# Completion wait among the Pool engine's set-up instructions in a raw-semaphore fp32r hi/lo non-local attention kernel

A Trainium2 kernel in raw Bass, reviewed for correctness before it was run.

## The reference

~~~python
import numpy as np
import jax
import jax.numpy as jnp
def _softmax(x, axis=-1):
    return jax.nn.softmax(x, axis=axis)
def _gelu(x):
    return jax.nn.gelu(x, approximate=True)
def _silu(x):
    return jax.nn.silu(x)
def _sigmoid(x):
    return jax.nn.sigmoid(x)
def _layernorm(x, axis=-1, eps=1e-05):
    m = jnp.mean(x, axis=axis, keepdims=True)
    v = jnp.var(x, axis=axis, keepdims=True)
    return (x - m) / jnp.sqrt(v + eps)
def _scatter_add(tgt, idx, src, axis=0):
    return tgt.at[idx].add(src)
def _segment_sum(src, seg, n):
    return jax.ops.segment_sum(src, seg, n)
kernel_name = 'mk_conv_seq_d1_conv_nchw512_r2_c1aab3'
def setup_inputs(seed: int=0):
    np.random.seed(seed)
    _w = jnp.asarray
    def _rec_inputs():
        import jax
        import jax.numpy as jnp
        _gk = jax.random.key(seed)
        x = 7.22e-05 + 1 * jax.random.normal(jax.random.fold_in(_gk, 1), (4, 256, 32, 32), jnp.float32)
        return x
    x = _rec_inputs()
    def _L0_conv_setup():
        import jax, jax.numpy as jnp
        import numpy as np
        C = 256
        CQK = C // 8
        key = jax.random.key(seed)
        ks = jax.random.split(key, 7)
        s = 0.02
        x = jax.random.normal(ks[0], (4, C, 32, 32), dtype=jnp.float32)
        Wq = jax.random.normal(ks[1], (CQK, C), dtype=jnp.float32) * s
        bq = jnp.zeros((CQK,), dtype=jnp.float32)
        Wk = jax.random.normal(ks[2], (CQK, C), dtype=jnp.float32) * s
        bk = jnp.zeros((CQK,), dtype=jnp.float32)
        Wv = jax.random.normal(ks[3], (C, C), dtype=jnp.float32) * s
        bv = jnp.zeros((C,), dtype=jnp.float32)
        return {'x': x, 'Wq': Wq, 'bq': bq, 'Wk': Wk, 'bk': bk, 'Wv': Wv, 'bv': bv}
    _L0_conv_all = _L0_conv_setup()
    _L0_conv_in = {k: v for k, v in _L0_conv_all.items() if k in ('Wq', 'bq', 'Wk', 'bk', 'Wv', 'bv')}
    del _L0_conv_all
    return {'x': x, 'L0_conv_Wq': _L0_conv_in['Wq'], 'L0_conv_bq': _L0_conv_in['bq'], 'L0_conv_Wk': _L0_conv_in['Wk'], 'L0_conv_bk': _L0_conv_in['bk'], 'L0_conv_Wv': _L0_conv_in['Wv'], 'L0_conv_bv': _L0_conv_in['bv']}
def reference(x, L0_conv_Wq, L0_conv_bq, L0_conv_Wk, L0_conv_bk, L0_conv_Wv, L0_conv_bv):
    import jax
    import jax.numpy as jnp
    def _L0_conv_ref(x, Wq, bq, Wk, bk, Wv, bv):
        import jax, jax.numpy as jnp
        import numpy as np
        C = 256
        CQK = C // 8
        B, Cc, W, H = x.shape
        N = W * H
        xf = x.reshape(B, Cc, N)
        q = jnp.einsum('oc,bcn->bon', Wq, xf) + bq[None, :, None]
        k = jnp.einsum('oc,bcn->bon', Wk, xf) + bk[None, :, None]
        v = jnp.einsum('oc,bcn->bon', Wv, xf) + bv[None, :, None]
        scores = jnp.einsum('bqi,bqj->bij', q, k)
        attn = jax.nn.softmax(scores, axis=-1)
        out = jnp.einsum('bcj,bij->bci', v, attn)
        return out.reshape(B, Cc, W, H) + x
    def _gn(v, G=32, eps=1e-05):
        B_, C_, H_, W_ = v.shape
        g = v.reshape(B_, G, C_ // G, H_, W_)
        m = jnp.mean(g, axis=(2, 3, 4), keepdims=True)
        s = jnp.var(g, axis=(2, 3, 4), keepdims=True)
        return ((g - m) / jnp.sqrt(s + eps)).reshape(v.shape)
    def _ln_c(v, eps=1e-06):
        m = jnp.mean(v, axis=1, keepdims=True)
        s = jnp.var(v, axis=1, keepdims=True)
        return (v - m) / jnp.sqrt(s + eps)
    def _ln_t(v, eps=1e-05):
        m = jnp.mean(v, axis=-1, keepdims=True)
        s = jnp.var(v, axis=-1, keepdims=True)
        return (v - m) / jnp.sqrt(s + eps)
    def _to_tokens(v):
        B_, C_, H_, W_ = v.shape
        return v.reshape(B_, C_, H_ * W_).transpose(0, 2, 1)
    def _from_tokens(t, like):
        B_, C_, H_, W_ = like.shape
        return t.transpose(0, 2, 1).reshape(B_, C_, H_, W_)
    x = _L0_conv_ref(x, L0_conv_Wq, L0_conv_bq, L0_conv_Wk, L0_conv_bk, L0_conv_Wv, L0_conv_bv)
    return x
_drawn_inputs = setup_inputs
def setup_inputs(seed=0):
    import zlib
    import numpy as np
    out = dict(_drawn_inputs(seed))
    spreads = {'L0_conv_bq': (0.0, 0.8), 'L0_conv_bk': (0.0, 0.8), 'L0_conv_bv': (0.0, 0.1)}
    factors = {'L0_conv_Wq': 4.268, 'L0_conv_Wk': 4.042, 'L0_conv_Wv': 3.241}
    for name, (base, spread) in spreads.items():
        noise = np.random.default_rng([zlib.crc32(name.encode()), seed]).standard_normal(out[name].shape)
        drawn = base * np.exp(spread * noise) if base else spread * noise
        out[name] = jnp.asarray(drawn.astype(out[name].dtype))
    for name, factor in factors.items():
        out[name] = (out[name] * factor).astype(out[name].dtype)
    return out
~~~

## The kernel before

This version failed with a data race:

~~~text
RaceCondition: Serialization hazard (Pool instruction with Q7 core 0 writing SBUF partitions 96-111 then Pool instruction with Q7 core 6 writing SBUF partitions 96-111): the earlier instruction is Pool instruction #9 and engine Pool is only synchronized with Pool instructions through #8 when the current instruction issues; two Q7 cores both reading, or both writing, the same 16 SBUF partitions at the same time can corrupt data and hang the Pool engine (seen on trn2 hardware). Make the Pool engine wait for the earlier instruction's completion before it issues the current one.
Earlier instruction:
I-199 :  PL Memset wait:S[eye_cut]>=1 out=[dt.float32@k_b_set+98304:[[1024, 2], [1, 1024]]] mode=Const constant=1065353216  update:S[ones_put]++1
Current instruction:
I-201 :  PL TensorCopy wait:S[wqk_cut]>=1 out=[dt.float32r@wqk_pair_set:[[256, 128], [128, 2], [1, 64]]] in=[dt.float32@wqk_hi_set:[[256, 128], [64, 4], [1, 32]]]  update:S[pair_made]++1
~~~

~~~python
from contextlib import ExitStack
import concourse.bass as bass
from concourse import mybir
def nonlocal_attention(nc, x, small, wv_t, out):
    fp32 = mybir.dt.float32
    fp32r = mybir.dt.float32r
    ALU = mybir.AluOpType
    ACT = mybir.ActivationFunctionType
    AX = mybir.AxisListType
    P = 128
    BATCH, C, N = x.shape
    CQK = C // 8
    CT = C // P
    HALF = N // 2
    QUARTER = N // 4
    JT = N // P
    TH = JT // 2
    VT = HALF // C
    PER = 2 * JT
    TILES = BATCH * PER
    RING = 8
    AHEAD = 2
    SHIFT = 3 * CQK
    K_A = SHIFT
    K_B = SHIFT + 2
    DMA = 16
    HI, LO = 0, 1
    SQUARE = 32
    def cut_by_act(n):
        return n % PER in ((0, 1, 6, 8, 9, 11) if n < PER else (0, 6, 8, 9, 11))
    def split_by_pool(n):
        return n % PER in (0, 9, 11, 13)
    S, QK, V = "scores", "project q, k", "project v"
    FRONT = {0: (S, 6, 0), 1: (S, 7, 0), 2: (QK, 0, 1), 3: (QK, 1, 1), 5: (V, 0, 1),
             6: (S, 0, 1), 7: (S, 1, 1), 8: (S, 2, 1), 9: (S, 3, 1), 11: (S, 4, 1),
             13: (S, 5, 1), 15: (V, 1, 1)}
    SLOT = {item[:2]: (n + 1) % 2 for n, item in enumerate(FRONT.values())}
    FIRST_FRONT = FRONT | {0: (S, 5, 0), 1: (S, 6, 0), 2: (S, 7, 0), 3: (QK, 0, 1), 4: (QK, 1, 1)}
    CUT_X = (4, 5, 6, 13)
    SPLIT_X = {5: (0, 1), 14: (2, 3)}
    x_v = x.rearrange("b (t p) n -> b p t n", p=P)
    out_v = out.rearrange("b (t p) n -> b p t n", p=P)
    ctx = ExitStack()
    with ctx:
        def sb(name, shape, dt=fp32):
            return ctx.enter_context(nc.sbuf_tensor(name, shape, dt))
        def sem(name):
            return ctx.enter_context(nc.semaphore(name))
        x_sb = sb("x_sb", [P, BATCH, CT, N])
        x_hi = sb("x_hi", [P, 2, CT, N], fp32r)
        x_lo = sb("x_lo", [P, 2, CT, N], fp32r)
        small_sb = sb("small_sb", [P, CT * P + 2 + CT])
        wqk = small_sb[:, 0:CT * P].rearrange("p (c m) -> p c m", m=P)
        bias = small_sb[:, CT * P:CT * P + 2]
        bv_sb = small_sb[:, CT * P + 2:CT * P + 2 + CT]
        wqk_hi = sb("wqk_hi", [P, CT, P], fp32r)
        wqk_lo = sb("wqk_lo", [P, CT, P], fp32r)
        wqk_pair = sb("wqk_pair", [P, CT, P], fp32r)
        qk_rest = sb("qk_rest", [P, N])
        wv = sb("wv", [P, CT, C])
        wv_hi = sb("wv_hi", [P, CT, C], fp32r)
        wv_lo = sb("wv_lo", [P, CT, C], fp32r)
        idle = sb("idle", [P, HALF], mybir.dt.bfloat16)
        eye = sb("eye", [P, P])
        eye_r = sb("eye_r", [P, P], fp32r)
        qk_parts = sb("qk_parts", [P, N], fp32r)
        q_a = sb("q_a", [P, N], fp32r)
        k_a = sb("k_a", [P, N], fp32r)
        q_b = sb("q_b", [P, N], fp32r)
        k_b = sb("k_b", [P, N], fp32r)
        v_hi = sb("v_hi", [P, 2, JT, C], fp32r)
        v_lo = sb("v_lo", [P, 2, JT, C], fp32r)
        dump = sb("dump", [P, 2, N])
        negmax = sb("negmax", [P, JT])
        rowsum = sb("rowsum", [P, JT])
        logsum = sb("logsum", [P, JT])
        shift = sb("shift", [P, JT])
        shift_parts = sb("shift_parts", [P, JT, SQUARE], fp32r)
        shift_rows = sb("shift_rows", [P, 2, P])
        w_full = sb("w_full", [P, RING, HALF])
        w_hi = sb("w_hi", [P, RING, HALF], fp32r)
        w_lo = sb("w_lo", [P, RING, HALF], fp32r)
        acc = ctx.enter_context(nc.psum_tensor("acc", [P, CT, HALF], fp32))
        st = ctx.enter_context(nc.psum_tensor("st", [P, 2, HALF], fp32))
        slot = [ctx.enter_context(nc.psum_tensor(f"slot{i}", [P, N], fp32)) for i in range(2)]
        x0_in = [sem(f"x0_in{i}") for i in range(3)]
        x1_in = sem("x1_in")
        x_in = sem("x_in")
        small_in = sem("small_in")
        wv_in = sem("wv_in")
        idle_made = sem("idle_made")
        eye_made = sem("eye_made")
        eye_cut = sem("eye_cut")
        ones_put = sem("ones_put")
        wqk_cut = sem("wqk_cut")
        wqk_split = sem("wqk_split")
        pair_made = sem("pair_made")
        wv_cut = sem("wv_cut")
        wv_split = sem("wv_split")
        x0_cut = sem("x0_cut")
        x0_split = sem("x0_split")
        x1_cut = sem("x1_cut")
        x1_split = sem("x1_split")
        x_cut = sem("x_cut")
        x_split = sem("x_split")
        k_hi_put = sem("k_hi_put")
        k_lo_put = sem("k_lo_put")
        q_hi_put = sem("q_hi_put")
        q_lo_put = sem("q_lo_put")
        q_dup_put = sem("q_dup_put")
        qk_ready = sem("qk_ready")
        qk_cut_done = sem("qk_cut_done")
        qk_rested = sem("qk_rested")
        qk_split = sem("qk_split")
        qa_in = [sem("qa_in0"), sem("qa_in1")]
        ka_in = [sem("ka_in0"), sem("ka_in1")]
        qb_in = [sem("qb_in0"), sem("qb_in1")]
        q_dup_in = [sem("q_dup_in0"), sem("q_dup_in1")]
        k_dup_in = [sem("k_dup_in0"), sem("k_dup_in1")]
        kb_in = [sem("kb_in0"), sem("kb_in1")]
        scores_ready = sem("scores_ready")
        negmax_ready = sem("negmax_ready")
        rowsum_ready = sem("rowsum_ready")
        logsum_ready = sem("logsum_ready")
        shift_full = sem("shift_full")
        shift_cut = sem("shift_cut")
        shift_ready = sem("shift_ready")
        zeros_put = sem("zeros_put")
        row_ready = sem("row_ready")
        row_put = sem("row_put")
        shift_turned = sem("shift_turned")
        row_in = [sem("row_in0"), sem("row_in1")]
        v_ready = sem("v_ready")
        v_cut = sem("v_cut")
        v_split = sem("v_split")
        st_ready = sem("st_ready")
        exp_done = sem("exp_done")
        w_cut_act = sem("w_cut_act")
        w_cut_dve = sem("w_cut_dve")
        w_split_pool = sem("w_split_pool")
        w_split_dve = sem("w_split_dve")
        av_done = sem("av_done")
        acc0_ready = sem("acc0_ready")
        acc_read = sem("acc_read")
        out_sent = [sem("out_sent0"), sem("out_sent1")]
        def cols(h):
            return slice(h * HALF, (h + 1) * HALF)
        def quarter(i):
            return slice(i * QUARTER, (i + 1) * QUARTER)
        def piece(i):
            return i // 2, cols(i % 2)
        Q_PARTS = (quarter(0), quarter(1), cols(1))
        def q_home(i):
            return qk_home(0, i // 2)[2 * CQK:3 * CQK, quarter(i) if i < 2 else cols(0)]
        def front(b, s):
            what, k, image = (FRONT if b else FIRST_FRONT).get(s, (None, 0, 0))
            return (what, k, image) if b + image < BATCH else (None, 0, 0)
        def flat(banks):
            return banks[:, :, :].rearrange("p i n -> p (i n)")
        FIRST_HOME = {0: flat(acc), 1: flat(st), 2: slot[0][:, :], 3: flat(acc),
                      4: slot[1][:, :], 5: slot[0][:, :], 6: slot[1][:, :], 7: slot[0][:, :]}
        FIRST_V = (slot[1][:, cols(1)], st[:, 1, :], slot[0][:, cols(0)], slot[0][:, cols(1)])
        def s_home(b, t):
            return FIRST_HOME[t] if b == 0 else slot[SLOT[S, t]][:, :]
        def v_home(b, i):
            return FIRST_V[i] if b == 0 else slot[SLOT[V, i // 2]][:, cols(i % 2)]
        def qk_home(b, h):
            return slot[SLOT[QK, h] if b else h][:, 0:HALF]
        def blocks(engine, dst, row, src_row, h, done):
            engine.dma_start(dst[row * CQK:(row + 1) * CQK, cols(h)].bitcast(fp32),
                             qk_parts[src_row * CQK:(src_row + 1) * CQK, cols(h)].bitcast(fp32)).then_inc(done, DMA)
        CUT_COUNT, SPLIT_COUNT = [], []
        for n in range(TILES):
            CUT_COUNT.append(sum(cut_by_act(m) == cut_by_act(n) for m in range(n + 1)))
            SPLIT_COUNT.append(sum(split_by_pool(m) == split_by_pool(n) for m in range(n + 1)))
        def wait_w_cut(engine, n):
            engine.wait_ge(w_cut_act if cut_by_act(n) else w_cut_dve, CUT_COUNT[n])
        def wait_w_split(engine, n):
            engine.wait_ge(w_split_pool if split_by_pool(n) else w_split_dve, SPLIT_COUNT[n])
        def wait_ring(engine, n):
            if n >= RING:
                engine.wait_ge(av_done, n - RING + 1)
        def rows_in(b, h):
            return 2 * DMA * (b if h == 0 else b + 1)
        block = ctx.enter_context(nc.Block())
        @block.sync
        def _(sp):
            sp.dma_start(x_sb[:, 0, 0, :], x_v[0, :, 0, :]).then_inc(x0_in[0], DMA)
            for h in range(2):
                sp.dma_start(x_sb[:, 0, 1, cols(h)], x_v[0, :, 1, cols(h)]).then_inc(x0_in[1 + h], DMA)
            sp.dma_start(wv[:, :, :], wv_t).then_inc(wv_in, DMA)
            sp.dma_start(x_sb[:, 1, :, :], x_v[1]).then_inc(x1_in, DMA)
            def first_stacks(b):
                sp.wait_ge(scores_ready, JT * b)
                for h in range(2):
                    sp.wait_ge(kb_in[h], DMA * b)
                    sp.wait_ge(qb_in[h], DMA * b)
                for h in range(2):
                    sp.wait_ge(qk_cut_done, 2 * (b - 1) + h + 1)
                    blocks(sp, k_a, 0, 0, h, ka_in[h])
                    blocks(sp, q_a, 0, 1, h, qa_in[h])
                for h in range(2):
                    sp.wait_ge(qk_split, 2 * (b - 1) + h + 1)
                    blocks(sp, k_a, 1, 2, h, ka_in[h])
                    blocks(sp, q_a, 2, 3, h, qa_in[h])
            def second_stack(dst, src, h, done):
                sp.dma_start(dst[0:SHIFT, cols(h)].bitcast(fp32), src[0:SHIFT, cols(h)].bitcast(fp32)).then_inc(done, DMA)
            for h in range(2):
                sp.wait_ge(k_lo_put, h + 1)
                sp.wait_ge(k_hi_put, h + 1)
                second_stack(k_b, k_a, h, kb_in[h])
                sp.wait_ge(q_lo_put, h + 2)
                sp.wait_ge(q_dup_put, h + 2)
                second_stack(q_b, q_a, h, qb_in[h])
            for b in range(2, BATCH):
                sp.dma_start(x_sb[:, b, :, :], x_v[b]).then_inc(x_in, DMA)
                sp.wait_ge(x_in, DMA * (b - 1))
            def send(b, h):
                sp.wait_ge(acc_read, 2 * (2 * b + h) + 2)
                sp.dma_start(out_v[b, :, :, cols(h)], x_sb[:, b, :, cols(h)]).then_inc(out_sent[h], DMA)
            for b in range(BATCH - 1):
                first_stacks(b + 1)
                sp.wait_ge(st_ready, PER * b + JT)
                sp.wait_ge(qa_in[0], 2 * DMA * (b + 1))
                sp.wait_ge(q_dup_in[0], DMA * (b + 1))
                second_stack(q_b, q_a, 0, qb_in[0])
                send(b, 0)
                sp.wait_ge(st_ready, PER * b + JT + TH)
                sp.wait_ge(ka_in[0], 2 * DMA * (b + 1))
                sp.wait_ge(k_dup_in[0], DMA * (b + 1))
                second_stack(k_b, k_a, 0, kb_in[0])
                sp.wait_ge(st_ready, PER * b + PER)
                sp.wait_ge(ka_in[1], 2 * DMA * (b + 1))
                sp.wait_ge(k_dup_in[1], DMA * (b + 1))
                second_stack(k_b, k_a, 1, kb_in[1])
                sp.wait_ge(qa_in[1], 2 * DMA * (b + 1))
                sp.wait_ge(q_dup_in[1], DMA * (b + 1))
                second_stack(q_b, q_a, 1, qb_in[1])
                send(b, 1)
            send(BATCH - 1, 0)
            for c in range(CT):
                sp.wait_ge(acc_read, 4 * BATCH - 1 + c)
                sp.dma_start(out_v[BATCH - 1, :, c, cols(1)], x_sb[:, BATCH - 1, c, cols(1)]).then_inc(out_sent[1], DMA)
            for h in range(2):
                sp.wait_ge(out_sent[h], DMA * (BATCH + h))
        @block.gpsimd
        def _(pool):
            nc.gpsimd.memset(eye[:, :], 0.0).then_inc(eye_made, 1)
            pool.wait_ge(eye_made, 1)
            nc.gpsimd.affine_select(out=eye[:, :], in_=eye[:, :], compare_op=ALU.not_equal, fill=1.0,
                                    base=0, pattern=[[-1, P]], channel_multiplier=1).then_inc(eye_made, 1)
            pool.wait_ge(eye_made, 2)
            nc.gpsimd.tensor_copy(eye_r[:, :], eye[:, :]).then_inc(eye_cut, 1)
            pool.wait_ge(eye_cut, 1)
            nc.gpsimd.memset(k_b[SHIFT:K_B, :].bitcast(fp32), 1.0).then_inc(ones_put, 1)
            def put_q_dup(i):
                pool.wait_ge(q_hi_put, i + 1)
                nc.gpsimd.tensor_copy(q_a[0:CQK, Q_PARTS[i]],
                                      q_a[2 * CQK:3 * CQK, Q_PARTS[i]].bitcast(fp32)).then_inc(q_dup_put, 1)
            def second_blocks(b, h):
                pool.wait_ge(scores_ready, JT * b)
                pool.wait_ge(kb_in[h], DMA * b)
                pool.wait_ge(qb_in[h], DMA * b)
                pool.wait_ge(qk_cut_done, 2 * (b - 1) + h + 1)
                blocks(pool, k_a, 2, 0, h, k_dup_in[h])
                blocks(pool, q_a, 1, 1, h, q_dup_in[h])
            def split_w(n):
                if not split_by_pool(n):
                    return
                pool.wait_ge(exp_done, n + 1)
                wait_w_cut(pool, n)
                wait_ring(pool, n)
                r = n % RING
                nc.gpsimd.tensor_tensor(w_lo[:, r, :], w_full[:, r, :],
                                        w_hi[:, r, :].bitcast(fp32), ALU.subtract).then_inc(w_split_pool, 1)
            def prepare_x1(i):
                if i == 0:
                    pool.wait_ge(x1_in, DMA)
                nc.gpsimd.tensor_copy(x_hi[:, 1, :, quarter(i)], x_sb[:, 1, :, quarter(i)]).then_inc(x1_cut, 1)
                pool.wait_ge(x1_cut, i + 1)
                nc.gpsimd.tensor_tensor(x_lo[:, 1, :, quarter(i)], x_sb[:, 1, :, quarter(i)],
                                        x_hi[:, 1, :, quarter(i)].bitcast(fp32), ALU.subtract).then_inc(x1_split, 1)
            for half, (parts, made) in enumerate(((wqk_hi, wqk_cut), (wqk_lo, wqk_split))):
                pool.wait_ge(made, 1)
                nc.gpsimd.tensor_copy(
                    wqk_pair[:, :, half * 2 * CQK:(half + 1) * 2 * CQK].rearrange("p c (g r) -> p c g r", g=2),
                    parts[:, :, :].bitcast(fp32).rearrange("p c (g d r) -> p c g d r", g=2, d=2)[:, :, :, 0, :],
                ).then_inc(pair_made, 1)
            pool.wait_ge(pair_made, 2)
            for i in range(3):
                put_q_dup(i)
            pool.wait_ge(q_dup_put, 3)
            prepare_x1(0)
            pool.wait_ge(x1_split, 1)
            for i in range(1, 3):
                prepare_x1(i)
            pool.wait_ge(shift_ready, 1)
            prepare_x1(3)
            for n in range(TILES):
                if n % PER == JT and n // PER + 1 < BATCH:
                    for h in range(2):
                        second_blocks(n // PER + 1, h)
                split_w(n)
        @block.scalar
        def _(act):
            act.dma_start(small_sb[:, :], small).then_inc(small_in, DMA)
            act.preload_act_table_set("natural_log_exp_and_others")
            for i in range(4):
                c, part = piece(i)
                act.wait_ge(x0_in[max(0, i - 1)], DMA)
                nc.scalar.activation(x_hi[:, 0, c, part], x_sb[:, 0, c, part], ACT.Copy).then_inc(x0_cut, 1)
            def cut_qk(b, h):
                act.wait_ge(qk_ready, 2 * b + h + 1)
                act.wait_ge(qb_in[h], DMA * b)
                act.wait_ge(kb_in[h], DMA * b)
                nc.scalar.activation(qk_parts[0:2 * CQK, cols(h)], qk_home(b, h)[0:2 * CQK, :],
                                     ACT.Identity, bias=bias[0:2 * CQK, 1:2]).then_inc(qk_cut_done, 1)
            def sum_exp(b, t):
                act.wait_ge(negmax_ready, JT * b + t + 1)
                if b == 0 and t in (2, 3):
                    act.wait_ge(rowsum_ready, t - 1)
                nc.scalar.activation(dump[:, t % 2, :], s_home(b, t), ACT.Exp,
                                     bias=negmax[:, t:t + 1], accum_out=rowsum[:, t:t + 1]).then_inc(rowsum_ready, 1)
            def log_sums(b, h):
                act.wait_ge(rowsum_ready, JT * b + TH * h + TH)
                nc.scalar.activation(logsum[:, TH * h:TH * h + TH], rowsum[:, TH * h:TH * h + TH],
                                     ACT.Ln).then_inc(logsum_ready, 1)
            def put_first_rows():
                act.wait_ge(row_ready, 1)
                nc.scalar.activation(q_b[SHIFT:K_B, cols(0)], st[0:2, 0, :], ACT.Copy).then_inc(row_put, 1)
            def send_rows(b, h):
                act.wait_ge(shift_turned, 2 * b + h)
                if b:
                    act.wait_ge(st_ready, PER * (b - 1) + JT * h + JT)
                for part in (HI, LO):
                    act.dma_start(q_b[SHIFT + part:SHIFT + part + 1, cols(h)].bitcast(fp32).rearrange("o (q n) -> o q n", n=P),
                                  shift_rows[part:P:SQUARE, h, :]).then_inc(row_in[h], DMA)
            def first_cut_v(i):
                act.wait_ge(v_ready, i + 1)
                nc.scalar.activation(v_hi[:, 0, VT * i:VT * i + VT, :],
                                     v_home(0, i).rearrange("p (j c) -> p j c", c=C), ACT.Copy).then_inc(v_cut, 1)
            def cut_v(b, i):
                act.wait_ge(v_ready, 4 * b + i + 1)
                if b > 1:
                    act.wait_ge(av_done, PER * (b - 1))
                nc.scalar.activation(v_hi[:, b % 2, VT * i:VT * i + VT, :],
                                     v_home(b, i).rearrange("p (j c) -> p j c", c=C), ACT.Copy).then_inc(v_cut, 1)
            def exp(n):
                r, j = n % RING, n % JT
                act.wait_ge(st_ready, n + 1)
                if cut_by_act(n):
                    wait_ring(act, n)
                    nc.scalar.activation(w_hi[:, r, :], st[:, j % 2, :], ACT.Exp).then_inc(w_cut_act, 1)
                if n >= RING:
                    wait_w_split(act, n - RING)
                nc.scalar.activation(w_full[:, r, :], st[:, j % 2, :], ACT.Exp).then_inc(exp_done, 1)
            def cut_x(b, i):
                if i == 0:
                    act.wait_ge(x_in, DMA * (b - 1))
                    act.wait_ge(v_ready, 4 * (b - 1))
                nc.scalar.activation(x_hi[:, b % 2, :, quarter(i)], x_sb[:, b, :, quarter(i)],
                                     ACT.Copy).then_inc(x_cut, 1)
            def put_k_hi(h):
                act.wait_ge(qk_ready, h + 1)
                nc.scalar.activation(k_a[0:2 * CQK, cols(h)], qk_home(0, h)[0:2 * CQK, :],
                                     ACT.Identity, bias=bias[0:2 * CQK, 0:1]).then_inc(k_hi_put, 1)
            def put_q_hi(i):
                act.wait_ge(qk_ready, i // 2 + 1)
                nc.scalar.activation(q_a[2 * CQK:3 * CQK, Q_PARTS[i]], q_home(i),
                                     ACT.Identity, bias=bias[2 * CQK:3 * CQK, 0:1]).then_inc(q_hi_put, 1)
            act.wait_ge(wv_in, DMA)
            nc.scalar.activation(wv_hi[:, :, :], wv[:, :, :], ACT.Copy).then_inc(wv_cut, 1)
            act.wait_ge(small_in, DMA)
            put_k_hi(0)
            put_q_hi(0)
            put_k_hi(1)
            put_q_hi(1)
            put_q_hi(2)
            first_cut_v(0)
            for t in range(TH):
                sum_exp(0, t)
            log_sums(0, 0)
            first_cut_v(1)
            first_cut_v(2)
            put_first_rows()
            exp(0)
            first_cut_v(3)
            exp(1)
            def turn(b):
                for s in range(PER):
                    if PER * b + s + AHEAD < TILES:
                        exp(PER * b + s + AHEAD)
                    if b == 0 and s == 0:
                        sum_exp(0, TH)
                    before, t, image = front(b, s - 2)
                    if before == S and t % TH == TH - 1:
                        send_rows(b + image, t // TH)
                    if s in CUT_X and b + 2 < BATCH:
                        cut_x(b + 2, CUT_X.index(s))
                    what, t, image = front(b, s - 1)
                    if what == S:
                        sum_exp(b + image, t)
                        if t % TH == TH - 1:
                            log_sums(b + image, t // TH)
                    what, k, image = front(b, s)
                    if what == QK:
                        cut_qk(b + 1, k)
                    if what == V:
                        for i in (2 * k, 2 * k + 1):
                            cut_v(b + 1, i)
            for b in range(BATCH):
                turn(b)
        @block.vector
        def _(dve):
            nc.vector.memset(idle[:, :], 0.0).then_inc(idle_made, 1)
            nc.vector.memset(shift_parts[:, :, :].bitcast(fp32), 0.0).then_inc(zeros_put, 1)
            dve.wait_ge(small_in, DMA)
            nc.vector.tensor_copy(wqk_hi[:, :, :], wqk[:, :, :]).then_inc(wqk_cut, 1)
            dve.wait_ge(wqk_cut, 1)
            nc.vector.tensor_tensor(wqk_lo[:, :, :], wqk[:, :, :], wqk_hi[:, :, :].bitcast(fp32),
                                    ALU.subtract).then_inc(wqk_split, 1)
            for i in range(4):
                c, part = piece(i)
                dve.wait_ge(x0_cut, i + 1)
                nc.vector.tensor_tensor(x_lo[:, 0, c, part], x_sb[:, 0, c, part],
                                        x_hi[:, 0, c, part].bitcast(fp32), ALU.subtract).then_inc(x0_split, 1)
            def split_x(b, i):
                dve.wait_ge(x_cut, 4 * (b - 2) + i + 1)
                nc.vector.tensor_tensor(x_lo[:, b % 2, :, quarter(i)], x_sb[:, b, :, quarter(i)],
                                        x_hi[:, b % 2, :, quarter(i)].bitcast(fp32), ALU.subtract).then_inc(x_split, 1)
            def put_k_lo(h):
                dve.wait_ge(k_hi_put, h + 1)
                nc.vector.scalar_tensor_tensor(
                    out=k_a[2 * CQK:3 * CQK, cols(h)], in0=qk_home(0, h)[0:CQK, :], scalar=bias[0:CQK, 0:1],
                    in1=k_a[0:CQK, cols(h)].bitcast(fp32), op0=ALU.add, op1=ALU.subtract).then_inc(k_lo_put, 1)
            def put_q_lo(i):
                dve.wait_ge(q_hi_put, i + 1)
                nc.vector.scalar_tensor_tensor(
                    out=q_a[CQK:2 * CQK, Q_PARTS[i]], in0=q_home(i), scalar=bias[2 * CQK:3 * CQK, 0:1],
                    in1=q_a[2 * CQK:3 * CQK, Q_PARTS[i]].bitcast(fp32),
                    op0=ALU.add, op1=ALU.subtract).then_inc(q_lo_put, 1)
            def split_qk(b, h):
                dve.wait_ge(qk_cut_done, 2 * (b - 1) + h + 1)
                nc.vector.scalar_tensor_tensor(
                    out=qk_rest[2 * CQK:P, cols(h)], in0=qk_home(b, h)[0:2 * CQK, :],
                    scalar=bias[0:2 * CQK, 1:2], in1=qk_parts[0:2 * CQK, cols(h)].bitcast(fp32),
                    op0=ALU.add, op1=ALU.subtract).then_inc(qk_rested, 1)
            def add_rest(b, h):
                dve.wait_ge(qk_rested, 2 * (b - 1) + h + 1)
                nc.vector.tensor_tensor(qk_parts[2 * CQK:P, cols(h)], qk_home(b, h)[2 * CQK:P, :],
                                        qk_rest[2 * CQK:P, cols(h)], ALU.add).then_inc(qk_split, 1)
            def row_max(b, t):
                dve.wait_ge(scores_ready, JT * b + t + 1)
                nc.vector.tensor_reduce(out=negmax[:, t:t + 1], in_=s_home(b, t),
                                        op=ALU.max, axis=AX.X, negate=True).then_inc(negmax_ready, 1)
            def shifts(b, h):
                part = slice(TH * h, TH * h + TH)
                if b == 0 and h == 0:
                    dve.wait_ge(zeros_put, 1)
                if b == 1 and h == 0:
                    dve.wait_ge(row_ready, 1)
                dve.wait_ge(logsum_ready, 2 * b + h + 1)
                nc.vector.tensor_tensor(shift[:, part], negmax[:, part], logsum[:, part],
                                        ALU.subtract).then_inc(shift_full, 1)
                dve.wait_ge(shift_full, 2 * b + h + 1)
                nc.vector.tensor_copy(shift_parts[:, part, HI], shift[:, part]).then_inc(shift_cut, 1)
                dve.wait_ge(shift_cut, 2 * b + h + 1)
                nc.vector.tensor_tensor(shift_parts[:, part, LO], shift[:, part],
                                        shift_parts[:, part, HI].bitcast(fp32), ALU.subtract).then_inc(shift_ready, 1)
            def turn_shifts(b, h):
                dve.wait_ge(shift_ready, 2 * b + h + 1)
                if b:
                    dve.wait_ge(row_in[h], rows_in(b - 1, h))
                nc.vector.transpose(shift_rows[:, h, :].rearrange("p (r t) -> p t r", t=TH),
                                    shift_parts[:, TH * h:TH * h + TH, :].bitcast(fp32)).then_inc(shift_turned, 1)
            def split_v(b, i):
                dve.wait_ge(v_cut, 4 * b + i + 1)
                nc.vector.tensor_tensor(v_lo[:, b % 2, VT * i:VT * i + VT, :],
                                        v_home(b, i).rearrange("p (j c) -> p j c", c=C),
                                        v_hi[:, b % 2, VT * i:VT * i + VT, :].bitcast(fp32), ALU.subtract).then_inc(v_split, 1)
            def cut_w(n):
                if cut_by_act(n):
                    return
                r = n % RING
                dve.wait_ge(exp_done, n + 1)
                wait_ring(dve, n)
                nc.vector.tensor_copy(w_hi[:, r, :], w_full[:, r, :]).then_inc(w_cut_dve, 1)
            def split_w(n):
                if split_by_pool(n):
                    return
                r = n % RING
                dve.wait_ge(exp_done, n + 1)
                wait_w_cut(dve, n)
                wait_ring(dve, n)
                nc.vector.tensor_tensor(w_lo[:, r, :], w_full[:, r, :],
                                        w_hi[:, r, :].bitcast(fp32), ALU.subtract).then_inc(w_split_dve, 1)
            def finish(b, h, c):
                if c == 0:
                    dve.wait_ge(acc0_ready, 2 * b + h + 1)
                else:
                    dve.wait_ge(av_done, PER * b + JT * h + JT)
                nc.vector.scalar_tensor_tensor(out=x_sb[:, b, c, cols(h)], in0=acc[:, c, :], scalar=bv_sb[:, c:c + 1],
                                               in1=x_sb[:, b, c, cols(h)], op0=ALU.add, op1=ALU.add).then_inc(acc_read, 1)
            dve.wait_ge(wv_cut, 1)
            nc.vector.tensor_tensor(wv_lo[:, :, :], wv[:, :, :], wv_hi[:, :, :].bitcast(fp32),
                                    ALU.subtract).then_inc(wv_split, 1)
            put_k_lo(0)
            put_q_lo(0)
            put_k_lo(1)
            put_q_lo(1)
            for t in range(TH):
                row_max(0, t)
            put_q_lo(2)
            split_v(0, 0)
            shifts(0, 0)
            split_v(0, 1)
            split_v(0, 2)
            row_max(0, TH)
            split_v(0, 3)
            for n in range(AHEAD):
                cut_w(n)
                split_w(n)
            def turn(b):
                for s in range(PER):
                    n = PER * b + s + AHEAD
                    what, k, image = front(b, s - 1)
                    before, t, its = front(b, s - 2)
                    if before == S and t % TH == TH - 1:
                        shifts(b + its, t // TH)
                        turn_shifts(b + its, t // TH)
                    if s % JT == JT - 1:
                        for c in range(CT):
                            finish(b, s // JT, c)
                    if n < TILES:
                        cut_w(n)
                    if what == QK:
                        split_qk(b + 1, k)
                    if n < TILES:
                        split_w(n)
                    if what == QK:
                        add_rest(b + 1, k)
                    if s in SPLIT_X and b + 2 < BATCH:
                        for i in SPLIT_X[s]:
                            split_x(b + 2, i)
                    if what == V:
                        for i in (2 * k, 2 * k + 1):
                            split_v(b + 1, i)
                    what, k, image = front(b, s)
                    if what == S:
                        row_max(b + image, k)
                    if s == PER - 1 and b + 1 < BATCH:
                        for i in (2, 3):
                            split_v(b + 1, i)
            for b in range(BATCH):
                turn(b)
        @block.tensor
        def _(pe):
            def group(dst, terms):
                for i, (lhs, rhs) in enumerate(terms):
                    last = nc.tensor.matmul(dst, lhs, rhs, start=(i == 0), stop=(i == len(terms) - 1))
                return last
            def project_qk(b, h):
                if b == 1:
                    pe.wait_ge(x1_split, 2 * h + 2)
                else:
                    pe.wait_ge(x_split, 4 * (b - 2) + 2 * h + 2)
                pe.wait_ge(rowsum_ready, JT * b - 1 + h)
                pe.wait_ge(pair_made, 2)
                def both_halves(c):
                    return nc.tensor.matmul(qk_home(b, h), wqk_pair[:, c, :], x_hi[:, b % 2, c, cols(h)],
                                            start=(c == 0), stop=(c == CT - 1))
                both_halves(0)
                for c in range(CT):
                    nc.tensor.matmul(qk_home(b, h)[0:2 * CQK, :], wqk_pair[:, c, 0:2 * CQK],
                                     x_lo[:, b % 2, c, cols(h)], start=False, stop=False)
                both_halves(CT - 1).then_inc(qk_ready, 1)
            def first_project_qk(i):
                c, part = piece(i)
                dst = qk_home(0, i % 2)
                if i == 0:
                    pe.wait_ge(wqk_cut, 1)
                pe.wait_ge(x0_cut, i + 1)
                nc.tensor.matmul(dst, wqk_hi[:, c, :], x_hi[:, 0, c, part], start=(c == 0), stop=False)
                if i == 0:
                    pe.wait_ge(wqk_split, 1)
                nc.tensor.matmul(dst, wqk_lo[:, c, :], x_hi[:, 0, c, part], start=False, stop=False)
                pe.wait_ge(x0_split, i + 1)
                last = nc.tensor.matmul(dst, wqk_hi[:, c, :], x_lo[:, 0, c, part], start=False, stop=(c == CT - 1))
                if c == CT - 1:
                    last.then_inc(qk_ready, 1)
            def pixels(b, t):
                if b == 0 and t < TH:
                    return q_a[0:K_A, t * P:(t + 1) * P]
                return q_a[0:K_A, cols(t // TH)].rearrange("p (n t) -> p t n", t=TH)[:, t % TH]
            def scores(b, t):
                if t == 0:
                    pe.wait_ge(qa_in[0], 2 * DMA * b)
                    pe.wait_ge(q_dup_in[0], DMA * b)
                    for h in range(2):
                        pe.wait_ge(ka_in[h], 2 * DMA * b)
                        pe.wait_ge(k_dup_in[h], DMA * b)
                if t == 1:
                    pe.wait_ge(v_split, 4 * b + 2)
                elif t == 7:
                    pe.wait_ge(v_split, 4 * b + 4)
                elif t:
                    pe.wait_ge(rowsum_ready, JT * b + t - (0 if t == 6 else 1))
                if t == TH:
                    pe.wait_ge(qa_in[1], 2 * DMA * b)
                    pe.wait_ge(q_dup_in[1], DMA * b)
                for h in range(2):
                    last = nc.tensor.matmul(s_home(b, t)[:, cols(h)], pixels(b, t),
                                            k_a[0:K_A, cols(h)], start=True, stop=True)
                last.then_inc(scores_ready, 1)
            def first_scores(t):
                if t == 2:
                    pe.wait_ge(q_dup_put, 2)
                    pe.wait_ge(q_lo_put, 2)
                elif t == 3:
                    pe.wait_ge(rowsum_ready, 1)
                elif t == TH:
                    pe.wait_ge(q_dup_put, 3)
                    pe.wait_ge(q_lo_put, 3)
                    pe.wait_ge(v_split, 1)
                elif t == TH + 1:
                    pe.wait_ge(v_split, 4)
                elif t > TH + 1:
                    pe.wait_ge(rowsum_ready, t - 1)
                for h in range(2):
                    if t == 0:
                        pe.wait_ge(k_lo_put, h + 1)
                    if t == 0 and h == 0:
                        pe.wait_ge(q_lo_put, 1)
                        pe.wait_ge(q_dup_put, 1)
                    last = nc.tensor.matmul(s_home(0, t)[:, cols(h)], pixels(0, t),
                                            k_a[0:K_A, cols(h)], start=True, stop=True)
                last.then_inc(scores_ready, 1)
            def v_tile(b, t):
                px = slice(t * P, (t + 1) * P)
                terms = [(xs[:, b % 2, c, px], w[:, c, :]) for c in range(CT)
                         for xs, w in ((x_hi, wv_hi), (x_hi, wv_lo), (x_lo, wv_hi))]
                last = group(v_home(b, t // VT)[:, t % VT * C:(t % VT + 1) * C], terms)
                if t % VT == VT - 1:
                    last.then_inc(v_ready, 1)
            def project_v(b, g):
                if g == 0:
                    pe.wait_ge(qk_split, 2 * b - 1)
                else:
                    pe.wait_ge(rowsum_ready, JT * b + 5)
                for t in range(TH * g, TH * g + TH):
                    v_tile(b, t)
            def first_rows():
                pe.wait_ge(shift_ready, 1)
                pe.wait_ge(eye_cut, 1)
                pe.wait_ge(ones_put, 1)
                for t in range(TH):
                    last = nc.tensor.matmul(st[0:2, 0, t * P:(t + 1) * P], shift_parts[:, t, 0:2],
                                            eye_r[:, :], start=True, stop=True)
                last.then_inc(row_ready, 1)
            def scores_t(n):
                b, h, j = n // PER, n % PER // JT, n % JT
                if n >= 2:
                    pe.wait_ge(exp_done, n - 1)
                if j == 0:
                    if b == 0 and h == 0:
                        pe.wait_ge(row_put, 1)
                    else:
                        pe.wait_ge(row_in[h], rows_in(b, h))
                    pe.wait_ge(qb_in[h], DMA * (b + 1))
                    if h == 0:
                        pe.wait_ge(kb_in[0], DMA * (b + 1))
                if j == TH and h == 0:
                    pe.wait_ge(kb_in[1], DMA * (b + 1))
                nc.tensor.matmul(st[:, j % 2, :], k_b[0:K_B, j * P:(j + 1) * P], q_b[0:K_B, cols(h)],
                                 start=True, stop=True).then_inc(st_ready, 1)
            def weigh_v(b, h, j):
                n = PER * b + JT * h + j
                r = j % RING
                if h == 0 and j % VT == 0:
                    pe.wait_ge(v_split, 4 * b + 1 + j // VT)
                wait_w_cut(pe, n)
                for c in range(CT):
                    ch = slice(c * P, (c + 1) * P)
                    if j == 0 and n:
                        pe.wait_ge(acc_read, 2 * (2 * b + h) + c - 1)
                    for v in (v_hi, v_lo):
                        nc.tensor.matmul(acc[:, c, :], v[:, b % 2, j, ch], w_hi[:, r, :],
                                         start=(j == 0 and v is v_hi), stop=False)
                    if j == JT - 1 and c == 0:
                        wait_w_split(pe, n)
                        nc.tensor.matmul(acc[:, c, :], v_hi[:, b % 2, j, ch], w_lo[:, r, :],
                                         start=False, stop=True).then_inc(acc0_ready, 1)
                wait_w_split(pe, n)
                for c in range(1 if j == JT - 1 else 0, CT):
                    last = nc.tensor.matmul(acc[:, c, :], v_hi[:, b % 2, j, c * P:(c + 1) * P], w_lo[:, r, :],
                                            start=False, stop=(j == JT - 1))
                last.then_inc(av_done, 1)
            def keep_busy(count, n):
                for i in range(count):
                    nc.tensor.matmul(st[:, 0, 0:n], idle[:, 0:P], idle[:, 0:n], start=True, stop=True)
            pe.wait_ge(idle_made, 1)
            keep_busy(18, QUARTER)
            for i in range(4):
                first_project_qk(i)
            pe.wait_ge(wv_split, 1)
            v_tile(0, 0)
            v_tile(0, 1)
            for t in range(TH):
                first_scores(t)
            pe.wait_ge(rowsum_ready, 2)
            v_tile(0, 2)
            v_tile(0, 3)
            pe.wait_ge(rowsum_ready, 3)
            v_tile(0, 4)
            v_tile(0, 5)
            first_rows()
            first_scores(TH)
            scores_t(0)
            v_tile(0, 6)
            v_tile(0, 7)
            pe.wait_ge(v_split, 2)
            scores_t(1)
            def turn(b):
                for s in range(PER):
                    if PER * b + s + AHEAD < TILES:
                        scores_t(PER * b + s + AHEAD)
                    what, k, image = front(b, s)
                    weigh_v(b, s // JT, s % JT)
                    if what == S:
                        if b + image:
                            scores(b + image, k)
                        else:
                            first_scores(k)
                    elif what == QK:
                        project_qk(b + 1, k)
                    elif what == V:
                        project_v(b + 1, k)
            for b in range(BATCH):
                turn(b)
_OUT = (4, 256, 32, 32)
def kernel(x, L0_conv_Wq, L0_conv_bq, L0_conv_Wk, L0_conv_bk, L0_conv_Wv, L0_conv_bv):
    import numpy as np
    import concourse.bacc as bacc
    from concourse.bass_utils import run_bass_kernel_spmd
    x, wq, bq, wk, bk, wv, bv = (np.asarray(a) for a in (
        x, L0_conv_Wq, L0_conv_bq, L0_conv_Wk, L0_conv_bk, L0_conv_Wv, L0_conv_bv))
    images, channels = x.shape[:2]
    def by_partition(w):
        return np.concatenate(np.split(w.T, channels // 128), axis=1)
    arrays = {
        "x": np.ascontiguousarray(x.reshape(images, channels, -1)),
        "small": np.ascontiguousarray(np.concatenate([
            by_partition(np.concatenate([wk, wk, wq, wq], axis=0)),
            np.stack([np.concatenate([bk, bk, bq, bq]), np.concatenate([bk, bq, bk, bq])], axis=1),
            bv.reshape(-1, 128).T], axis=1)),
        "wv_t": np.ascontiguousarray(by_partition(wv)).reshape(128, -1, channels),
    }
    nc = bacc.Bacc("TRN2", target_bir_lowering=False, num_devices=1)
    args = [nc.dram_tensor(n, a.shape, mybir.dt.from_np(a.dtype), kind="ExternalInput").ap() for n, a in arrays.items()]
    out = nc.dram_tensor("out", arrays["x"].shape, mybir.dt.float32, kind="ExternalOutput").ap()
    nonlocal_attention(nc, *args, out)
    r = run_bass_kernel_spmd(nc, [arrays], core_ids=[0])
    return r.results[0]["out"].reshape(x.shape)
~~~

## The change

The kernel computes non-local attention over four images. It splits every operand into fp32r high and low parts, and folds minus the row maximum minus the log of the row sum into two extra contraction rows, so that one `Exp` yields finished attention weights. The Pool engine prepares the identity, the ones rows of `k_b`, the paired q/k weights, the duplicate q block and the second image's split. The change makes Pool wait for the ones rows to be written before it issues its next instruction, so that two Q7 cores never write the same partitions at once.

~~~diff
--- before.py
+++ after.py
@@ -252,8 +252,9 @@
             pool.wait_ge(eye_made, 2)
             nc.gpsimd.tensor_copy(eye_r[:, :], eye[:, :]).then_inc(eye_cut, 1)
             pool.wait_ge(eye_cut, 1)
             nc.gpsimd.memset(k_b[SHIFT:K_B, :].bitcast(fp32), 1.0).then_inc(ones_put, 1)
+            pool.wait_ge(ones_put, 1)
             def put_q_dup(i):
                 pool.wait_ge(q_hi_put, i + 1)
                 nc.gpsimd.tensor_copy(q_a[0:CQK, Q_PARTS[i]],
                                       q_a[2 * CQK:3 * CQK, Q_PARTS[i]].bitcast(fp32)).then_inc(q_dup_put, 1)
~~~

## The check

The check is the build for the chip, then a run in the instruction-level simulator with its race detector on. The run must end, and the outputs must be finite and agree with the reference within bounds. The ways it can end:

A. it passes
B. a data race: two accesses to the same memory (SBUF, PSUM or DRAM) that nothing orders, a PSUM bank conflict among them
C. a semaphore race: a wait that different increments can meet, or an increment or clear that is not ordered with a wait and can change what the wait sees
D. deadlock or hang: instructions wait on each other for ever, whether the build finds the cycle, the simulator stops, or the run times out
E. NaN or inf turns up in an output or on the way
F. wrong values: finite, but they differ from the reference by more than the check allows
G. a read of memory that was never written or still holds another tile's data, or an access out of bounds
H. the build refuses the kernel: no space, an operand or instruction that the hardware rules do not allow, or a check of the builder such as low-precision accumulation
I. the chip stops the program with an error

## The review, before the run

**The reported hazard.** `memset(k_b[SHIFT:K_B, :])` starts at partition 96, and the tool message shows core 0 serving it. The next Pool instruction, the `wqk_pair` copy, covers 128 partitions, so core 6 writes 96-111. The Trainium skill's "GPSIMD Engine Reference" says consecutive Pool instructions do not hold the cores back from each other. `pool.wait_ge(ones_put, 1)` now stands between them. `ones_put` has one increment, so the wait can be met and cannot hang. PE's own `wait_ge(ones_put, 1)` is unaffected.

**Remaining Pool order.**
- `eye` memset, `affine_select`, `eye_r` copy and ones memset are each fenced (`eye_made` 1 and 2, `eye_cut` 1).
- The two `wqk_pair` copies use the same core for the same partitions.
- `put_q_dup` reads 64-95 and writes 0-31 with an offset mapping. It is fenced by `pair_made` 2 before and `q_dup_put` 3 after. The three copies share cores.
- `prepare_x1` and `split_w` cover 128 partitions. RAW inside `prepare_x1` is fenced by `x1_cut`.

**PSUM slots.** The steady sequence alternates slots.
- S6 waits rowsum 8b+6; S7 waits `v_split` 4b+4.
- The next image's QK0 and QK1 wait rowsum 8b+7 and 8b+8.
- V0 waits `qk_split`; S0 is covered through `ka_in[1]`; S1 waits `v_split` 4b+2; V1 waits rowsum 8b+5.
- In the prologue, `acc`, `st` and both slots are each released by a rowsum, `v_split`, `q_lo_put` or `row_put` wait before reuse.
- `st` banks: `exp_done >= n-1`. `acc`: `acc_read` 2(2b+h)+c-1. Safe.

**Ring of 8.** `w_full` waits for the split of n-8. `w_hi` and `w_lo` wait `av_done` n-7. The CUT and SPLIT counts are per producer, so no wait mixes two engines. Safe.

**q/k stacks.** `first_stacks` and `second_blocks` wait `scores_ready` 8b plus `kb_in` and `qb_in` 16b. `cut_qk` overwrites `qk_parts` only after both second stacks, which themselves waited on all six block DMAs of that half. `ka_in` and `qa_in` reach 32b from two DMAs and are always waited at the full total. Safe.

**Shift rows.** `row_in` totals match `rows_in`. The transpose places pixel 4n+t of the half at the index that `send_rows` copies. Image 0's first half uses contiguous pixels and the identity matmul. Zeros, `row_ready` and `shift_turned` order the reuses.

**Act WAW on `dump`.** t=2 and 3 have explicit waits. Later tiles inherit one through PE's rowsum waits and `negmax_ready`, except image 0's t=5, which Act's own `rowsum_ready` wait in `log_sums(0, 0)` covers.

**End of run.** `out_sent` reaches 64 and 80, matching `DMA * (BATCH + h)`. `acc_read` ends at 16. The SP, Act, DVE, PE and Pool orders show no cycle at s=6 (row and stack DMAs) or s=14 (next image's `q_b`, `k_b`).

**Numerics and memory.** Only lo·lo terms are dropped, and the bias columns match both weight layouts. SBUF is about 190 KiB of the 208 usable, and PSUM is exactly eight banks. `k_b` and `q_b` rows 96-97 are written before use.

**Least trusted place.** In the prologue, DVE's `put_q_lo(0)` waits only for `q_hi_put >= 1`. It reads bank 0 of slot 0, partitions 64-95. Act's `put_q_hi(1)` reads other columns of the same bank and quadrant, and no semaphore orders the two. Estimated from the cycle tables, the first ends roughly when the second starts. The skill's "PSUM — Partial Sum Buffer" counts a read against a read as a collision. No value is at risk from ordinary data order, so this matters only if the detector reports unordered reads of one bank and quadrant. The earlier run stopped before reaching this point, so it clears nothing here.

Everything else that was followed closes on a quoted wait, and the edit itself answers the reported pair.

A 0.67, B 0.22, C 0.02, D 0.03, E 0.01, F 0.02, G 0.01, H 0.01, I 0.01

Forecast: A

## The result

The version failed with a data race.

~~~text
PsumBankConflict: PSUM bank conflict (core 0): DVE READ(slot0) and the earlier Activation READ(slot0) both use PSUM bank 4, partitions 64-95, and nothing orders them: the earlier instruction is Activation instruction #10 and engine DVE is only synchronized with Activation instructions through #8. Two engines may not access one 2048-byte PSUM bank within the same 32-partition quadrant at the same time, reads included and whether or not their bytes overlap (here partitions 64-95 on Activation and 64-95 on DVE): the bank is one single-ported RAM per partition and the hardware does not arbitrate. On trn2 the NEFF runs to completion and NRT reports TRAINIUM_NC_ERROR_TYPE_PSUM_COLLISION (NRT_EXEC_COMPLETED_WITH_ERR, code 1004), a colliding read can return corrupted data and a colliding Activation or DVE write is mostly dropped; measured for every pairing of a PE write, an Activation read or write and a DVE read or write in one block, clean across quadrants and across banks. Order the two with a semaphore wait, or put them on different banks. (neuron-cc's scheduler fences such pairs, in a pass concourse does not run; Tile serializes the accesses to each PSUM bank.)
Prior Instruction I-349 : ACT Activation wait:S[qk_ready]>=1 out=[dt.float32r@q_a_set+65792:[[1024, 32], [1, 256]]] in=[dt.float32@slot0_set+65792:[[1024, 32], [1, 256]], dt.float32@small_sb_set+16896:[[260, 32], [1, 1]], 1, 0] func=ActivationFunctionType.Identity  update:S[q_hi_put]++1
Current Instruction I-783 : DVE TensorScalarPtr wait:S[q_hi_put]>=1 out=[dt.float32r@q_a_set+32768:[[1024, 32], [1, 256]]] in=[dt.float32@slot0_set+65536:[[1024, 32], [1, 256]], dt.float32@small_sb_set+16896:[[260, 32], [1, 1]], dt.float32@q_a_set+65536:[[1024, 32], [1, 256]]] op0=AluOpType.add reverse0=False op1=AluOpType.subtract reverse1=False apply_transpose=False is_tensor_scalar_addr=False is_scalar_tensor_tensor=True is_tensor_tensor_scan=False negate_second_output=False  update:S[q_lo_put]++1
~~~

## The repair

A later version passed the same check. Against the failing version:

~~~diff
--- before.py
+++ after.py
@@ -367,6 +367,8 @@
                                      ACT.Identity, bias=bias[0:2 * CQK, 0:1]).then_inc(k_hi_put, 1)
             def put_q_hi(i):
                 act.wait_ge(qk_ready, i // 2 + 1)
+                if i == 1:
+                    act.wait_ge(q_lo_put, 1)
                 nc.scalar.activation(q_a[2 * CQK:3 * CQK, Q_PARTS[i]], q_home(i),
                                      ACT.Identity, bias=bias[2 * CQK:3 * CQK, 0:1]).then_inc(q_hi_put, 1)
             act.wait_ge(wv_in, DMA)
~~~

## Why

**The two instructions.** The tool's operands identify the pair.

- The Activation read starts at `slot0_set+65792`. With 1024 columns per partition that is partition 64, column 256, over 32 partitions and 256 columns. This is `q_home(1)`, read by `put_q_hi(1)`, whose wait `qk_ready>=1` comes from `act.wait_ge(qk_ready, i // 2 + 1)`.
- The DVE read starts at `slot0_set+65536`, which is partition 64, column 0. Its output `q_a_set+32768` is partition 32, column 0. This is `put_q_lo(0)`.

**Why they collide.** `acc` and `st` take two banks each, so `slot0` begins at bank 4. A bank holds 512 fp32 columns. Quarters 0 and 1 are columns 0-255 and 256-511, both in bank 4. Both reads cover partitions 64-95, so they share one bank and quadrant without sharing a byte.

**Why nothing orders them.** Act's code order is `put_k_hi(0)`, `put_q_hi(0)`, `put_k_hi(1)`, `put_q_hi(1)`. DVE's is `put_k_lo(0)`, `put_q_lo(0)`, `put_k_lo(1)`, `put_q_lo(1)`.

`put_q_lo(0)` waits `dve.wait_ge(q_hi_put, i + 1)`, that is 1, so it knows only that `put_q_hi(0)` is done. That matches "only synchronized with Activation instructions through #8": the next Act instruction, #9, is `put_k_hi(1)`, and #10 is `put_q_hi(1)`.

In the other direction, `put_q_hi(1)` waits only for PE, through `qk_ready`. It never learns that DVE has finished. The two reads may run at the same time.

**Neighbouring pairs are ordered or apart.**

- `put_q_lo(1)` waits `q_hi_put` 2.
- `put_q_hi(2)` reads `slot1`, while `put_q_lo(0)` and `put_q_lo(1)` read `slot0`.
- `put_q_lo(2)` waits `q_hi_put` 3.
- `put_k_lo(0)` reads partitions 0-31, a different quadrant from `put_q_hi(0)` and `put_q_hi(1)`.

Only quarter 0's low part against quarter 1's high part is open, because the first half of q is cut in two pieces within one bank.

**The change under review.** `pool.wait_ge(ones_put, 1)` orders the ones memset before the `wqk_pair` copy. The Pool message is gone, so it did what it was written for. It has no part in this conflict: neither instruction is on Pool, and the Act and DVE lines are unchanged. The earlier run stopped at the Pool hazard and never reported on them.

**The repair.** Both added lines matter:

- `if i == 1:` confines the wait to the one open piece.
- `act.wait_ge(q_lo_put, 1)` holds `put_q_hi(1)` until `put_q_lo(0)` has completed, since that is the first increment of `q_lo_put`.

This is a real ordering of the two bank accesses, not a silencing of the check. It makes no cycle. In code order, `put_q_hi(0)` precedes the new waiter on Act, and the holder `put_q_lo(0)` needs only `put_q_hi(0)` and DVE's earlier work. The later version passed the same check.

**Not settled.** No run shows whether the two reads overlap in time on a chip, or what the wait costs.

## On a chip

By the Trainium skill's "PSUM — Partial Sum Buffer", a ScalarE read and a VectorE read of one bank and quadrant that overlap in time raise `PSUM_COLLISION`, end the run with status 1004 and mostly return wrong data, even at disjoint columns. Here that could corrupt the high or low part of q for image 0. Whether these two reads overlap on a chip was not run; the code leaves it to timing.

## The review in hindsight

The review named the exact pair, `put_q_lo(0)` against `put_q_hi(1)`, with the right bank and quadrant, and said "no semaphore orders the two". It then forecast A and gave B 0.22.

The step that went wrong is "Estimated from the cycle tables, the first ends roughly when the second starts". No numbers were shown, and a time estimate is not an ordering. From `k_hi_put` 1, the tables give Act 357 + 570 = 927 ns before `put_q_hi(1)` starts. DVE takes 658 + 392 = 1050 ns before `put_q_lo(0)` ends. That is an overlap of about 0.1 µs if `qk_ready` 2 is already met and DVE is free (not run). The figure leaves out semaphore delays and the extra time of the bias pointers, so it decides nothing either way.

The second step was "this matters only if the detector reports unordered reads of one bank and quadrant". The review had just stated that a read against a read collides, and the check names a PSUM bank conflict among data races. A suspicion that no line of code closes should have decided the letter.

The checks of the Pool edit were right.

## What to carry to other kernels

When two engines read one PSUM tensor in pieces, check order by bank and 32-partition quadrant, not by bytes, and count reads against reads. A per-piece handshake in one direction can leave piece i on the consumer open against piece i+1 on the producer when both lie in one bank and quadrant; look for the wait going back, direct or through another engine. When a change clears one race report, the code the earlier run never reached is still untested, and a timing estimate does not replace a semaphore.
